# A change to a kernel

A Trainium2 kernel in raw Bass. Each change is traced through the code before it is run; then its result is given, and at the end why.

## The inputs

From the reference program:

~~~python
kernel_name = 'mk_macaron_d2_jaxref_r8_8c9dd1'
~~~

The reference program's inputs, by name, type and shape:

~~~text
L0_attn_x: float32 [4, 512, 128]
L0_attn_W_qkv: float32 [128, 3072]
L0_attn_RF: float32 [16, 64, 64]
L0_attn_W_out: float32 [1024, 128]
L0_attn_b_out: float32 [128]
L0_ffn_w_gate: float32 [16, 128]
L0_ffn_w1_e: float32 [16, 64, 128]
L0_ffn_w3_e: float32 [16, 64, 128]
L0_ffn_w2_e: float32 [16, 128, 64]
L0_ffn_w1_s: float32 [128, 128]
L0_ffn_w3_s: float32 [128, 128]
L0_ffn_w2_s: float32 [128, 128]
L1_attn_w_qkv: float32 [128, 3072]
L1_attn_w_o: float32 [1024, 128]
L1_attn_log_p: float32 [16, 1, 1]
L1_attn_log_a: float32 [16, 1, 1]
L1_attn_w1: float32 [32, 32]
L1_attn_b1: float32 [32]
L1_attn_w2: float32 [32, 16]
L1_attn_b2: float32 [16]
L1_ffn_Wg: float32 [128, 512]
L1_ffn_bg: float32 [512]
L1_ffn_Wu: float32 [128, 512]
L1_ffn_bu: float32 [512]
L1_ffn_Wd: float32 [512, 128]
L1_ffn_bd: float32 [128]
L1_ffn_Wq: float32 [128, 512]
L1_ffn_keys: float32 [4, 64, 2, 64]
L1_ffn_down_embed: float32 [512, 128]
L1_ffn_up_embed: float32 [512, 128]
~~~

## The kernel

This version passes the check below. Parts that the changes do not touch are left out, as marked.

~~~python
from contextlib import ExitStack
from concourse import bass, mybir
F32 = mybir.dt.float32
F16 = mybir.dt.float16
BF16 = mybir.dt.bfloat16
ALU = mybir.AluOpType
ACT = mybir.ActivationFunctionType
AX_X = mybir.AxisListType.X
class Lane:
    def __init__(self, sem):
        self.sem = sem
        self.items = []
        self.n = 0
    def add(self, fn, after=(), mark=True):
        self.items.append((fn, tuple(after), mark))
        if mark:
            self.n += 1
        return (self.sem, self.n)
    def issue(self, eng):
        seen = {}
        for fn, after, mark in self.items:
            for sem, value in after:
                if seen.get(sem.name, 0) < value:
                    eng.wait_ge(sem, value)
                    seen[sem.name] = value
            ins = fn(eng)
            if mark:
                ins.then_inc(self.sem, 1)
class Slot:
    def __init__(self, ap):
        self.ap = ap
        self.free = []
    def take(self):
        waits, self.free = self.free, []
        return waits
class Ring:
    def __init__(self, slots):
        self.slots = slots
        self.i = 0
    def next(self):
        s = self.slots[self.i % len(self.slots)]
        self.i += 1
        return s
def build(nc, t, out):
    with ExitStack() as ctx:
        def sb(name, shape, dt=F32):
            return ctx.enter_context(nc.sbuf_tensor(name, shape, dt))
        def sem(name):
            return ctx.enter_context(nc.semaphore(name))
        pe, act, dve, pool, sp = (Lane(sem(n)) for n in ("s_pe", "s_act", "s_dve", "s_pool", "s_sp"))
        PS = [Slot(ctx.enter_context(nc.psum_tensor(f"ps{i}", [128, 512], F32))) for i in range(8)]
# ... lines 52 to 54 left out
        idf = sb("idf", [128, 128])
        idb = sb("idb", [128, 128], BF16)
        ones = sb("ones", [128, 128])
        tri = sb("tri", [128, 4, 4])
        small = sb("small", [128, 1024])
        park = sb("park", [128, 4096])
        def half(a, n):
            return park[:, a:a + n // 2].bitcast(F16)
        wgu_h, wgu_l = half(0, 1024), half(512, 1024)
        wk_h, wk_l = half(1024, 512), half(1280, 512)
        de_h, de_l = half(1536, 512), half(1792, 512)
        wdue = park[:, 2048:3072].rearrange("p (b n) -> p b n", b=8)
        parked = nc.dram_tensor("parked", (128, 3072), F32, kind="Internal").ap()
        bgu = sb("bgu", [128, 8])
        rows = sb("rows", [1, 256])
        wa_h, wa_l = sb("wa_h", [128, 5120], F16), sb("wa_l", [128, 5120], F16)
        wo_h, wo_l = sb("wo_h", [128, 1024], F16), sb("wo_l", [128, 1024], F16)
        cs = sb("cs", [128, 2, 512])
        ws_h, ws_l = sb("ws_h", [128, 128], F16), sb("ws_l", [128, 128], F16)
        idh = sb("idh", [128, 128], F16)
        w2b = sb("w2b", [128, 64])
        b1c = sb("b1c", [128, 1])
        b2r = sb("b2r", [128, 1])
        ct_h, ct_l = sb("ct_h", [128, 640], F16), sb("ct_l", [128, 640], F16)
        pa = sb("pa", [128, 4])
        pab = sb("pab", [128, 2, 16])
        b2b = sb("b2b", [128, 16])
        reg0 = sb("reg0", [128, 8192])
        o = 0
        def r0(n, dt=F32):
            nonlocal o
            w = n if dt == F32 else n // 2
            v = reg0[:, o:o + w]
            o += w
            return v if dt == F32 else v.bitcast(dt)
        w13_h, w13_l = r0(2304, F16), r0(2304, F16)
        w2 = r0(1152).rearrange("p (b n) -> p b n", b=9)
        wg_h, wg_l = r0(16, F16), r0(16, F16)
        wq_h, wq_l = r0(1024, F16), r0(1024, F16)
        wkr_h, wkr_l = r0(1024, F16), r0(1024, F16)
        wv_h, wv_l = r0(1024, F16), r0(1024, F16)
        wout = r0(1024).rearrange("p (b n) -> p b n", b=8)
        sel = r0(1024, BF16)[0:48, :].rearrange("p (b n) -> p b n", b=8)
        assert o <= 8192
        kn = reg0[:, :].rearrange("p (h v) -> p h v", h=16)
        NW = 24608
        work = sb("work", [128, NW])
        def wk(a, n, dt=F32):
            assert a + n <= NW
            v = work[:, a:a + n]
            return v if dt == F32 else v.bitcast(dt)
        ctb = wk(23000, 1024, BF16)[0:48, :]
        def mm(o_, l, r, start, stop, after=(), mark=False):
            return pe.add(lambda e: e.matmul(o_, l, r, start=start, stop=stop), after, mark)
        def tp(o_, i_, ident, after=(), mark=False):
            return pe.add(lambda e: e.transpose(o_, i_, ident), after, mark)
        def af(o_, i_, f, after=(), **kw):
            return act.add(lambda e: e.activation(o_, i_, f, **kw), after)
        def tt(lane, o_, a, b, op, after=()):
            return lane.add(lambda e: e.tensor_tensor(o_, a, b, op), after)
        def ts(lane, o_, a, s1, s2, op0, op1=None, after=()):
            if op1 is None:
                return lane.add(lambda e: e.tensor_scalar(o_, a, s1, None, op0), after)
            return lane.add(lambda e: e.tensor_scalar(o_, a, s1, s2, op0, op1), after)
        def stt(o_, a, s, b, op0, op1, after=(), **kw):
            return dve.add(lambda e: e.scalar_tensor_tensor(out=o_, in0=a, scalar=s, in1=b, op0=op0, op1=op1, **kw),
                           after)
        def cp(lane, o_, i_, after=()):
            return lane.add(lambda e: e.tensor_copy(o_, i_), after)
        def red(o_, i_, op, after=()):
            return dve.add(lambda e: e.tensor_reduce(o_, i_, AX_X, op), after)
        def ms(lane, o_, v, after=()):
            return lane.add(lambda e: e.memset(o_, v), after)
        loads = {}
        def load(key, dst, src, after=(), lane=sp):
            if key not in loads:
                loads[key] = [sem(f"l_{key}"), 0]
            s = loads[key]
            s[1] += 16
            sm = s[0]
            lane.add(lambda e: e.dma_start(dst, src).then_inc(sm, 16), after, False)
        def got(key):
            return (loads[key][0], loads[key][1])
        xin = t["x"].rearrange("b (q p) d -> p (b q) d", p=128)
# ... lines 139 to 141 left out
        st = 14000
# ... lines 143 to 149 left out
        s_qk = wk(st + 2320, 2048).rearrange("p (b n) -> p b n", b=16)
        s_wv = wk(st + 4368, 1024)
        s_rf = wk(st + 5392, 1024).rearrange("p (b n) -> p b n", b=8)
        load("a0", s_qk, t["wqkT"])
        load("a0", s_rf, t["rf"])
        load("a0", s_wv, t["wv0"])
        load("a0", wout, t["wout"])
        s_gu = wk(st + 6416, 1024)
        s_wqT = wk(st + 7440, 512).rearrange("p (b n) -> p b n", b=4)
        s_key = wk(st + 7952, 512).rearrange("p (b n) -> p b n", b=4)
        s_de = wk(st + 8464, 512)
        load("f1", s_gu, t["wgu"])
        load("f1", s_wqT, t["wqT"])
# ... lines 163 to 166 left out
        load("f1", rows[:, :], t["rows"])
        load("a1", cs[:, :, :], t["c_rope"])
        load("a1", w2b[:, :], t["w2b"])
        load("a1", b1c[:, :], t["b1c"])
        load("a1", b2r[64:128, :], t["b2r"])
        load("a1", pa[:, 0:1], t["lp_c"])
        load("a1", pa[:, 1:2], t["la_c"])
        load("a1", pab[:, :, :], t["pab"])
        load("a1", b2b[:, :], t["b2b"])
        k_ones = ms(dve, ones[:, :], 1.0)
        k_idb = cp(dve, idb[:, :], idf[:, :], [got("id")])
        k_idh = cp(dve, idh[:, :], idf[:, :], [got("id")])
        k_idf = got("id")
        k_sel = cp(dve, sel.rearrange("p b n -> p (b n)"), wk(23000, 1024)[0:48, :], [got("cst")])
        def split(hi, lo, src, after, lane):
            a = af(hi, src, ACT.Copy, after)
            return tt(lane, lo, src, hi, ALU.subtract, [a, *after])
        k_gate = split(wg_h, wg_l, s_gate, [got("w13")], dve)
        k_w13 = split(w13_h, w13_l, s_w13, [got("w13")], dve)
        k_wv = split(wv_h, wv_l, s_wv, [got("a0")], pool)
        k_gu = split(wgu_h, wgu_l, s_gu, [got("f1")], pool)
        k_de = split(de_h, de_l, s_de, [got("f1")], pool)
        def fold(dst_h, dst_l, lefts, rights, n, after, ring):
            done = []
            for q in range(n):
# ... lines 192 to 196 left out
                h, l = dst_h[:, 512 * q:512 * q + 512], dst_l[:, 512 * q:512 * q + 512]
                a = af(h, bk.ap[:, :], ACT.Copy, [m])
                d = tt(dve, l, bk.ap[:, :], h, ALU.subtract, [a, m])
                bk.free = [d]
                done.append(d)
            return done[-1]
        mv = small[:, 0:32].rearrange("p (t s) -> p t s", s=2)
        rs = small[:, 32:96].rearrange("p (k t) -> p k t", t=16)
        bst = small[:, 96:192].rearrange("p (t s) -> p t s", s=6)
        XH = [Slot(park[:, 3072 + 512 * i:3584 + 512 * i].rearrange("p (t d) -> p t d", t=4)) for i in range(2)]
        xh_ring = Ring(XH)
        xt_free = []
        EPS = 1e-5
        def layernorm(x_ready, banks):
            nonlocal xt_free
            xt_wait, xt_free = xt_free, []
            done = []
            ring = Ring(banks)
            for c in range(4):
                r = slice(4 * c, 4 * c + 4)
                for i in range(4 * c, 4 * c + 4):
                    b = dve.add(lambda e, i=i: e.bn_stats(bst[:, i, :], x[:, i, :]), x_ready[c])
                for i in range(4 * c, 4 * c + 4):
                    a = dve.add(lambda e, i=i: e.bn_aggr(mv[:, i, :], bst[:, i, :]), [b])
                v = ts(dve, rs[:, 0, r], mv[:, r, 1], EPS, None, ALU.add, after=[a])
                s = af(rs[:, 1, r], rs[:, 0, r], ACT.Sqrt, [v])
                i0 = dve.add(lambda e, r=r: e.reciprocal(rs[:, 2, r], rs[:, 1, r]), [s])
                n1 = tt(dve, rs[:, 1, r], rs[:, 2, r], rs[:, 2, r], ALU.mult, [i0])
                n2 = tt(dve, rs[:, 1, r], rs[:, 1, r], rs[:, 0, r], ALU.mult, [n1])
                n3 = ts(dve, rs[:, 1, r], rs[:, 1, r], -0.5, 1.5, ALU.mult, ALU.add, [n2])
                n4 = tt(dve, rs[:, 2, r], rs[:, 2, r], rs[:, 1, r], ALU.mult, [n3])
                xs = xh_ring.next()
                w = xs.take()
                for j in range(4):
                    i = 4 * c + j
                    h = ts(dve, xs.ap[:, j, :], x[:, i, :], mv[:, i, 0:1], rs[:, 2, i:i + 1], ALU.subtract,
                           ALU.mult, [n4, *w])
                bk = ring.next()
                w = bk.take()
                for j in range(4):
                    m = tp(bk.ap[:, 128 * j:128 * j + 128], xs.ap[:, j, :], idf[:, :], [h, k_idf, *w], j == 3)
                xs.free = [m]
                s_ = slice(512 * c, 512 * c + 512)
                a = af(xth[:, s_], bk.ap[:, :], ACT.Copy, [m, *xt_wait])
                d = tt(dve, xtl[:, s_], bk.ap[:, :], xth[:, s_], ALU.subtract, [a, m, *xt_wait])
                bk.free = [d]
                done.append(d)
            return done
        def proj_t(o_, wh, wl, c, after, mark=True):
            s_ = slice(512 * c, 512 * c + 512)
            mm(o_, wh, xth[:, s_], True, False, after)
            mm(o_, wh, xtl[:, s_], False, False)
            return mm(o_, wl, xth[:, s_], False, True, mark=mark)
        def proj_n(o_, wh, wl, i, after, mark=True):
            s_ = slice(128 * i, 128 * i + 128)
            mm(o_, xth[:, s_], wh, True, False, after)
            mm(o_, xth[:, s_], wl, False, False)
            return mm(o_, xtl[:, s_], wh, False, True, mark=mark)
# ... lines 255 to 278 left out
        def ffn0(x_ready):
            nonlocal ct_free, xt_free
            H = [Slot(wk(4608 * i, 4608).rearrange("p (b n) -> p b n", b=9)) for i in range(2)]
            SG = Ring([Slot(wk(9216 + 512 * i, 512)) for i in range(3)])
            HU = Ring([Slot(wk(10752 + 512 * i, 512)) for i in range(3)])
            xt = layernorm(x_ready, [PS[7], PS[6]])
            G = wk(12288, 1600)
            S = G[:, 0:256].rearrange("p (t e) -> p t e", t=16)
# ... lines 287 to 367 left out
            def down(c, h_done):
                bk = PS[6]
                w = bk.take()
                for j in range(4):
                    for b_ in range(9):
                        m = mm(bk.ap[:, 128 * j:128 * j + 128], H[c % 2].ap[:, b_, 128 * j:128 * j + 128], w2[:, b_, :],
                               b_ == 0, b_ == 8, [h_done, got("w2"), *w], j == 3 and b_ == 8)
                H[c % 2].free = [m]
                xv = x[:, 4 * c:4 * c + 4, :].rearrange("p t d -> p (t d)")
                f = stt(xv, bk.ap[:, :], 0.5, xv, ALU.mult, ALU.add, [m])
                bk.free = [f]
                x_done.append([f])
                return m
# ... lines 381 to 389 left out
        def attn0(x_ready):
            nonlocal ct_free, xt_free
            PK = wk(0, 4096).rearrange("p (t n) -> p t n", t=4)
            VV = wk(4096, 4096).rearrange("p (t n) -> p t n", t=4)
            PQ = wk(8192, 4096).rearrange("p (b n) -> p b n", b=8)
            KVT = wk(12288, 1024).rearrange("p (b n) -> p b n", b=8)
            KW = wk(13312, 1024).rearrange("p (b n) -> p b n", b=8)
            KS = wk(14336, 16).rearrange("p (b n) -> p b n", b=8)
            NR = wk(14352, 64).rearrange("p (t e) -> p t e", t=4)
# ... lines 399 to 502 left out
        def ffn1(x_ready):
            nonlocal xt_free
            PT = wk(0, 8192).rearrange("p (b n) -> p b n", b=4)
            HF = [Slot(wk(8192 + 4096 * i, 4096).rearrange("p (b n) -> p b n", b=8)) for i in range(2)]
            SG = Ring([Slot(wk(16384 + 512 * i, 512)) for i in range(2)])
            SM = Ring([Slot(wk(17408 + 512 * i, 512)) for i in range(2)])
            DD = Ring([Slot(wk(18432 + 2048 * i, 2048)) for i in range(1)])
            EE = Ring([Slot(wk(20480 + 512 * i, 512)) for i in range(3)])
            PP = Ring([Slot(wk(22016 + 512 * i, 512)) for i in range(2)])
            TK = Ring([Slot(wk(23040 + 400 * i, 400)) for i in range(2)])
# ... lines 513 to 516 left out
            def back(i, pp, f):
                bk = tr.next()
                w = bk.take()
                for q in range(4):
                    m = tp(bk.ap[:, 128 * q:128 * q + 128], pp.ap[:, 128 * q:128 * q + 128], idf[:, :], [f, *w], q == 3)
                pp.free = [m]
                a = af(PT[:, :, 128 * i:128 * i + 128], bk.ap[:, :].rearrange("p (b n) -> p b n", b=4), ACT.Copy,
                       [m, *work_free])
                bk.free = [a]
                ptd.append(a)
# ... lines 527 to 617 left out
            def down(c, h_done):
                bk = PS[6]
                w = bk.take()
                for j in range(4):
                    o_ = bk.ap[:, 128 * j:128 * j + 128]
                    mm(o_, ones[0:1, :], rows[0:1, 128:256], True, False, [got("f1"), k_ones, *w])
                    for b_ in range(8):
                        m = mm(o_, HF[c % 2].ap[:, b_, 128 * j:128 * j + 128], wdue[:, b_, :], False, b_ == 7,
                               [h_done, k_fold1], j == 3 and b_ == 7)
                HF[c % 2].free = [m]
                xv = x[:, 4 * c:4 * c + 4, :].rearrange("p t d -> p (t d)")
                f = stt(xv, bk.ap[:, :], 0.5, xv, ALU.mult, ALU.add, [m])
                bk.free = [f]
                x_done.append([f])
                return m
            hd = [None] * 4
            for c in range(5):
                if c < 4:
                    hd[c] = up(c)
                if c > 0:
                    m = down(c - 1, hd[c - 1])
            xt_free = [m]
            return x_done, [m, x_done[-1][0], dh[3]]
        def tables1():
            w = [*work_free, got("a1"), got("dst")]
            dn = wk(0, 512)
            dt_ = wk(512, 640)
            tmp = wk(1152, 8192).rearrange("p (h v) -> p h v", h=16)
            kt, w1d, w1k = wk(9344, 640), wk(9984, 128), wk(10112, 128)
            z = af(pa[:, 0:2], pa[:, 0:2], ACT.Exp, w)
            z = af(pab[:, :, :], pab[:, :, :], ACT.Exp, w)
            z = af(pa[:, 0:2], pa[:, 0:2], ACT.Ln, [z], bias=1.0)
            z = af(pab[:, :, :], pab[:, :, :], ACT.Ln, [z], bias=1.0)
            a = af(kt, dt_, ACT.Ln, [z, *w], scale=pa[:, 1:2], bias=1.0)
            n0 = ts(dve, pa[:, 2:3], pa[:, 0:1], -1.0, None, ALU.mult, after=[z])
            n1 = ts(dve, pab[:, 0, :], pab[:, 0, :], -1.0, None, ALU.mult, after=[z])
            k1 = ts(dve, kt, kt, pa[:, 2:3], None, ALU.mult, after=[a, n0])
            d = tt(dve, w1k[0:64, :], w1k[0:64, :], w1d[0:64, :], ALU.subtract, w)
            h = af(ws_h[:, :], w1d, ACT.Copy, w)
            e = tt(dve, ws_l[:, :], w1d, ws_h[:, :], ALU.subtract, [h])
            done = [e]
            for bk, r in ((PS[4], slice(0, 512)), (PS[6], slice(512, 640))):
                v = bk.ap[:, 0:r.stop - r.start]
                m = mm(v, w1k[0:64, :], kt[0:64, r], True, True, [d, k1, *bk.take()], True)
                h = af(ct_h[:, r], v, ACT.Copy, [m])
                e = tt(dve, ct_l[:, r], v, ct_h[:, r], ALU.subtract, [h, m])
                bk.free = [e]
                done.append(e)
            bk = PS[5]
            m = mm(bk.ap[:, 0:1], w1d[64:128, :], b2r[64:128, :], True, True, [*w, *bk.take()], True)
            e = tt(dve, b1c[:, :], b1c[:, :], bk.ap[:, 0:1], ALU.subtract, [m])
            bk.free = [e]
            done.append(e)
            for h in range(16):
                a = af(tmp[:, h, :], dn, ACT.Ln, [z, *w], scale=pab[:, 1, h:h + 1], bias=1.0)
                k2 = ts(dve, kn[:, h, :], tmp[:, h, :], pab[:, 0, h:h + 1], b2b[:, h:h + 1], ALU.mult, ALU.add,
                        [a, n1, *reg0_free])
            return [*done, k2]
        def attn1(x_ready):
            nonlocal xt_free
            tabs = tables1()
            FA = wk(0, 8192)
            QH, QL, KH, KL = (wk(8192 + 2048 * i, 2048, F16).rearrange("p (b n) -> p b n", b=8) for i in range(4))
            vx = sb("vx", [128, 2, 2, 16, 65], F16)
            VX = [(vx[:, i, 0], vx[:, i, 1]) for i in range(2)]
            VX += [tuple(wk(16384 + 1040 * i + 520 * j, 520, F16).rearrange("p (h d) -> p h d", h=16)
                         for j in range(2)) for i in range(2)]
            TB = Ring([Slot(wk(18464 + 256 * i, 256, F16)) for i in range(4)])
            HL = Ring([Slot(v.rearrange("p (g s n) -> p g s n", g=8, s=2))
                       for v in (wk(19488, 512, F16), wk(20000, 512, F16), half(3072, 1024), half(3584, 1024))])
            GB = Ring([Slot(wk(20512 + 512 * i, 512)) for i in range(4)])
            PB = Ring([Slot(park[:, 512 * i:512 * i + 512]) for i in range(4)])
            TP = Ring([Slot(v) for v in (wk(22560, 512, F16), half(2048, 1024), half(2560, 1024))])
            mxc = wk(23072, 256).rearrange("p (h q) -> p h q", h=16)
            OO = wk(23584, 1024)
            mx = small[:, 832:848]
            rd = small[:, 848:864]
            xt = layernorm(x_ready, [PS[7], PS[6]])
            for v in VX:
                ms(dve, v[0][:, :, 64:65], 1.0, work_free)
                v1 = ms(dve, v[1][:, :, 64:65], 0.0, work_free)
            qk_ring = Ring([PS[0], PS[1]])
            tr = Ring([PS[2], PS[3]])
            gr = Ring([PS[4], PS[5]])
            pv_ring = Ring([PS[6], PS[7], PS[4], PS[5]])
            wf = [*work_free, *tabs]
            for b_ in PB.slots + HL.slots + TP.slots:
                b_.free = [*xt, *x_ready[3], *wf]
            ident = idf[:, :]
            st = {"qt": [], "vx": [], "oo": [], "mx": [], "mc": [], "v": None, "q": {}, "f": [[]] * 16}
            x_done = [[] for _ in range(4)]
            def project_qk(c, b0, b1, on):
                def step(p, off, hi, lo, b0, b1, lane):
                    n = off + 128 * p
                    m0 = proj_t(b0.ap[:, :], wa_h[:, n:n + 128], wa_l[:, n:n + 128], c, [xt[c], *k_wa, *b0.take()])
                    n += 1024
                    m1 = proj_t(b1.ap[:, :], wa_h[:, n:n + 128], wa_l[:, n:n + 128], c, b1.take())
                    ra, rb = PB.next(), PB.next()
                    a = tt(dve, ra.ap, b0.ap[:, :], cs[:, 0, :], ALU.mult, [m0, got("a1"), *ra.take()])
                    b = tt(dve, rb.ap, b1.ap[:, :], cs[:, 1, :], ALU.mult, [m1, *rb.take()])
                    b0.free = [a]
                    b1.free = [b]
                    q_ = tt(pool, ra.ap, ra.ap, rb.ap, ALU.add, [a, b])
                    rb.free = [q_]
                    h = af(hi[:, p, :], ra.ap, ACT.Copy, [q_, *st["qt"], *wf])
                    l = tt(lane, lo[:, p, :], ra.ap, hi[:, p, :], ALU.subtract, [h, q_, *st["qt"], *wf])
                    ra.free = [l]
                    st["q"][lane.sem.name] = l
                i = 0
                for p in range(8):
                    for off, hi, lo in ((0, QH, QL), (2048, KH, KL)):
                        r = (p, off, hi, lo, b0.next(), b1.next(), on[i % len(on)])
                        i += 1
                        yield lambda r=r: step(*r)
            def project_v(c):
                pr = Ring([PS[0], PS[1]])
                for j in range(4):
                    for n in range(2):
                        bk = pr.next()
                        s_ = slice(4096 + 512 * n, 4096 + 512 * n + 512)
                        m = proj_n(bk.ap[:, :], wa_h[:, s_], wa_l[:, s_], 4 * c + j, bk.take())
                        hi, lo = (v[:, 8 * n:8 * n + 8, 0:64] for v in VX[j])
                        v = bk.ap[:, :].rearrange("p (h d) -> p h d", h=8)
                        h = af(hi, v, ACT.Copy, [m, *st["vx"], *wf])
                        v_ = tt(dve, lo, v, hi, ALU.subtract, [h, m, *st["vx"], *wf])
                        bk.free = [v_]
                st["v"] = v_
            class Unit:
                pass
            def score(u, h):
                J, i0 = u.J, u.i0
                bk = qk_ring.next()
                r = slice(64 * (h % 2), 64 * (h % 2) + 64)
                qh, ql, kh, kl = QH[r, h // 2, i0:i0 + 128], QL[r, h // 2, i0:i0 + 128], KH[r, h // 2, 0:J], \
                    KL[r, h // 2, 0:J]
                mm(bk.ap[:, 0:J], ql, kh, True, False, [*st["q"].values(), *bk.take()])
                mm(bk.ap[:, 0:J], qh, kh, False, False)
                m = mm(bk.ap[:, 0:J], qh, kl, False, True, mark=True)
                u.s0 = stt(u.F[:, 0:J // 4, h, :], bk.ap[:, 0:J].rearrange("p (a b) -> p a b", b=4), 0.125,
                           kn[:, h, 512 - J:512].rearrange("p (a b) -> p a b", b=4), ALU.mult, ALU.add,
                           [m, *st["f"][h], *wf])
                bk.free = [u.s0]
                st["qt"] = [m]
            def cut(u, q):
                hl = HL.next()
                w = hl.take()
                v = u.FL[:, 512 * q:512 * q + 512].rearrange("p (g n) -> p g n", g=8)
                a = af(hl.ap[:, :, 0, :], v, ACT.Copy, [u.s0, *w])
                b = tt(pool, hl.ap[:, :, 1, :], v, hl.ap[:, :, 0, :], ALU.subtract, [a, u.s0, *w])
                return hl, b
            def turn(hl, b, k):
                tb, bk = TB.next(), tr.next()
                v = bk.ap[:, 0:256].bitcast(F16)
                w = bk.take()
                for g in range(4):
                    n = 128 * (3 - g)
                    m_ = tp(v[:, n:n + 128], hl.ap[:, 4 * k + g].rearrange("p s n -> p (s n)"), idh[:, :],
                            [b, k_idh, *w], g == 3)
                if k == 1:
                    hl.free = [m_]
                c_ = cp(dve, tb.ap, v, [m_, *tb.take()])
                bk.free = [c_]
                return tb, c_
            def sliding(tab, n):
                v = tab[:, n:n + 128]
                return bass.AP(v.tensor, v.offset, [[640, 128], [4, 4], [1, 128]])
            def hidden_mix(u, h, m):
                def out_(g):
                    bk, w, k, gb, z = m
                    n, f = 256 * k + 64 * g, 128 * (3 - g)
                    return mm(bk.ap[:, n:n + 64], gb.ap[:, f:f + 128], w2b[:, :], True, True, [z, *w], g == 3)
                m_ = hb = None
                if h:
                    q, k, tb, ready = h
                    bk = gr.next()
                    o4 = bk.ap[:, :].rearrange("p (g n) -> p g n", g=4)
                    n = 128 + u.i0 - 32 * q - 16 * k - 12
                    w = [*bk.take(), *tabs, k_idh]
                for g in range(4):
                    if h:
                        if g < 2:
                            mm(o4, idh[:, :], sliding((ct_h, ct_l)[g], n), g == 0, False, w)
                        else:
                            e = mm(bk.ap[:, :], (ws_h, ws_l)[g - 2][:, :], tb.ap, False, g == 3, [ready], g == 3)
                    if m:
                        m_ = out_(g)
                if m:
                    m[3].free = [m_]
                if h:
                    tb.free = [e]
                    gb = GB.next()
                    z = af(gb.ap, bk.ap[:, :], ACT.Gelu, [e, *gb.take()], bias=b1c[:, 0:1])
                    bk.free = [z]
                    hb = (gb, z)
                return hb, m_
            def mlp(u, fill):
                nq = 4 * (u.it + 1)
                order = list(range(nq - 4, nq)) + list(range(nq - 4))
                steps = [(q, k) for q in order for k in range(2)]
                cuts = [cut(u, q) for q in order[:2]]
                ta, hb, late, u.marks = [], [], [], []
                for n in range(len(steps) + 3):
                    if n < len(steps):
                        q, k = steps[n]
                        if k == 0 and n // 2 + 2 < len(order):
                            cuts.append(cut(u, order[n // 2 + 2]))
                        ta.append(turn(*cuts[n // 2], k))
                    h = m = None
                    if 1 <= n <= len(steps):
                        h = (*steps[n - 1], *ta[n - 1])
                    if n >= 3:
                        q, k = steps[n - 3]
                        if k == 0:
                            wb = qk_ring.next()
                            ww = wb.take()
                        m = (wb, ww, k, *hb[n - 3])
                    r, m_ = hidden_mix(u, h, m)
                    if 1 <= n and fill:
                        fill.pop(0)()
                    if r:
                        hb.append(r)
                    if n >= 3 and k == 1:
                        fv = u.FL[:, 512 * q:512 * q + 512]
                        f_ = tt(dve, fv, fv, wb.ap[:, :], ALU.add, [m_, cuts[(n - 3) // 2][1]])
                        wb.free = [f_]
                        v = fv.rearrange("p (a h b) -> p a h b", h=16, b=4)
                        if q >= nq - 4:
                            d = 32 * q - u.i0
                            f_ = pool.add(lambda e, v=v, d=d: e.affine_select(
                                out=v, in_=v, compare_op=ALU.is_ge, fill=-3.0e38, base=-d,
                                pattern=[[-4, 8], [0, 16], [-1, 4]], channel_multiplier=1), [f_])
                            u.marks.append(f_)
                        late.append((q, v, f_))
                        if len(late) > 2 and q < nq - 4 or len(late) > 4:
                            peak(late.pop(0), u)
                while fill:
                    fill.pop(0)()
                for r in late:
                    peak(r, u)
                u.marks.append(f_)
            def peak(r, u):
                q, v, f = r
                u.mc = dve.add(lambda e: e.tensor_reduce(mxc[:, :, q], v.rearrange("p a h b -> p h a b"),
                                                         mybir.AxisListType.XY, ALU.max), [f, *st["mc"]])
            def window(u, nxt):
                J, it, c = u.J, u.it, u.c
                nq = 4 * (it + 1)
                b = red(mx, mxc[:, :, 0:nq], ALU.max, [u.mc, *st["mx"]])
                st["mc"] = [b]
                b = ts(dve, mx, mx, -1.0, None, ALU.mult, after=[b])
                ex, tps = [], []
                for k in range(20):
                    if k < 16:
                        pb = PB.next()
                        e_ = af(pb.ap[:, 0:J].rearrange("p (a b) -> p a b", b=4), u.F[:, 0:J // 4, k, :], ACT.Exp,
                                [b, *u.marks, *pb.take()], bias=mx[:, k:k + 1])
                        ex.append((pb, e_))
                        st["f"][k] = [e_]
                    if 1 <= k <= 16:
                        pb, e_ = ex[k - 1]
                        bk, tb = tr.next(), TP.next()
                        w = bk.take()
                        for jt in range(it + 1):
                            m = tp(bk.ap[:, 128 * jt:128 * jt + 128], pb.ap[:, 128 * jt:128 * jt + 128], ident,
                                   [e_, *w], jt == it)
                        pb.free = [m]
                        tps.append((tb, halves(bk, tb, J, m)))
                    if nxt and 1 <= k <= 16:
                        score(nxt, k - 1)
                    if 2 <= k <= 17:
                        h = k - 2
                        tb, a = tps[h]
                        if h % 4 == 0:
                            pvb = pv_ring.next()
                            w = pvb.take()
                        o_ = pvb.ap[:, 65 * (h % 4):65 * (h % 4) + 65]
                        for jt in range(it + 1):
                            n = 128 * jt
                            vh, vl = VX[jt][0][:, h, :], VX[jt][1][:, h, :]
                            mm(o_, tb.ap[:, 512 + n:640 + n], vh, jt == 0, False, [a, st["v"], v1, *w])
                            mm(o_, tb.ap[:, n:n + 128], vh, False, False)
                            m = mm(o_, tb.ap[:, n:n + 128], vl, False, jt == it, mark=jt == it)
                        tb.free = [m]
                        if h % 4 == 3:
                            v = pvb.ap[:, 0:260].rearrange("p (h d) -> p h d", h=4)
                            r_ = rd[:, h - 3:h + 1]
                            a = dve.add(lambda e, v=v, r_=r_: e.reciprocal(r_, v[:, :, 64]), [m])
                            o2 = OO[:, 64 * (h - 3):64 * h + 64].rearrange("p (h d) -> p h d", h=4)
                            u.b = tt(dve, o2, v[:, :, 0:64], r_.unsqueeze(2).to_broadcast([128, 4, 64]),
                                     ALU.mult, [a, *st["oo"], *wf])
                            pvb.free = [u.b]
                st["mx"] = [ex[-1][1]]
                st["vx"] = [m]
            def halves(bk, tb, J, m):
                h = af(tb.ap[:, 0:J], bk.ap[:, 0:J], ACT.Copy, [m, *tb.take()])
                l = tt(dve, tb.ap[:, 512:512 + J], bk.ap[:, 0:J], tb.ap[:, 0:J], ALU.subtract, [h, m])
                bk.free = [l]
                return l
            def project_out(u):
                c, it, b = u.c, u.it, u.b
                tbs = []
                def turned(q):
                    bk, tb = tr.next(), TP.next()
                    w = bk.take()
                    for i in range(4):
                        n = 512 * q + 128 * i
                        m = tp(bk.ap[:, 128 * i:128 * i + 128], OO[:, n:n + 128], ident, [b, *w], i == 3)
                    tbs.append((tb, halves(bk, tb, 512, m)))
                    st["oo"] = [m]
                def product():
                    bk = PS[7]
                    w = bk.take()
                    o_ = bk.ap[:, 0:128]
                    for q in range(2):
                        tb, a = tbs[q]
                        for i in range(4):
                            n, r = 128 * i, slice(512 * q + 128 * i, 512 * q + 128 * i + 128)
                            mm(o_, tb.ap[:, 512 + n:640 + n], wo_h[:, r], q == 0 and i == 0, False, [a, *k_wa, *w])
                            mm(o_, tb.ap[:, n:n + 128], wo_h[:, r], False, False)
                            m = mm(o_, tb.ap[:, n:n + 128], wo_l[:, r], False, q == 1 and i == 3, mark=i == 3)
                        tb.free = [m]
                    xv = x[:, 4 * c + it, :]
                    f = tt(dve, xv, o_, xv, ALU.add, [m])
                    bk.free = [f]
                    x_done[c].append(f)
                    u.end = [m, f]
                return [lambda: turned(0), lambda: turned(1), product]
            def unit(c, it):
                u = Unit()
                u.c, u.it, u.i0, u.J = c, it, 128 * it, 128 * (it + 1)
                u.FL = FA[:, 0:16 * u.J]
                u.F = u.FL.rearrange("p (a h b) -> p a h b", h=16, b=4)
                return u
            units = [unit(c, it) for c in range(4) for it in range(4)]
            for f in project_qk(0, Ring([PS[0], PS[1]]), Ring([PS[4], PS[5]]), [dve, pool]):
                f()
            for h in range(16):
                score(units[0], h)
            project_v(0)
            fill = []
            for u, nxt in zip(units, [*units[1:], None]):
                if u.it == 3 and u.c < 3:
                    for f in project_qk(u.c + 1, Ring([PS[6]]), Ring([PS[7]]), [pool]):
                        fill += [f, lambda: None]
                mlp(u, fill)
                window(u, nxt)
                if nxt and nxt.it == 0:
                    project_v(nxt.c)
                fill = project_out(u)
            for f in fill:
                f()
            prev = u
            m_v = st["v"]
            xt_free = [m_v]
            return x_done, prev.end
        work_free, reg0_free = [], []
        k_rf = got("a0")
        fr = Ring([PS[1], PS[2]])
        fold(wq_h, wq_l, [s_qk[:, p, :] for p in range(8)], [s_rf[:, p, :] for p in range(8)], 2, [k_rf], fr)
        k_fold0 = fold(wkr_h, wkr_l, [s_qk[:, 8 + p, :] for p in range(8)], [s_rf[:, p, :] for p in range(8)], 2,
                       [k_rf], fr)
        k_fold1 = fold(wk_h, wk_l, [s_wqT[:, p, :] for p in range(4)], [s_key[:, p, :] for p in range(4)], 1,
                       [got("f1")], fr)
        xr, free = ffn0([[got(f"x{c}")] for c in range(4)])
        k_wa = []
        stage = Ring([Slot(wk(16400 + 1024 * i, 1024)) for i in range(6)])
        for i in range(5):
            s_ = stage.next()
            load(f"wa{i}", s_.ap, t["wa"][:, 1024 * i:1024 * i + 1024], [k_fold1, k_fold0, k_de, k_gu, k_wv])
            k_wa.append(split(wa_h[:, 1024 * i:1024 * i + 1024], wa_l[:, 1024 * i:1024 * i + 1024], s_.ap,
                              [got(f"wa{i}")], pool))
        s_ = stage.next()
        load("wo", s_.ap, t["wo"], [k_fold1, k_fold0, k_de, k_gu, k_wv])
        k_wa.append(split(wo_h[:, :], wo_l[:, :], s_.ap, [got("wo")], pool))
        work_free = free
        xr, free = attn0(xr)
        work_free = free
        xr, free = ffn0(xr)
        work_free = [*free, *k_wa]
        reg0_free = free
        xr, free = ffn1(xr)
        work_free = free
        load("dst", wk(0, 512), t["c_dn"], work_free)
        load("dst", wk(512, 640), t["c_dt"], work_free)
        load("dst", wk(9984, 128), t["w1d"], work_free)
        load("dst", wk(10112, 128)[0:64, :], t["w1k"], work_free)
        s_park = sem("s_park")
        sp.add(lambda e: e.dma_start(parked, park[:, 0:3072]).then_inc(s_park, 16), [k_gu, k_de, k_fold1, got("f1")],
               False)
        xr, free = attn1([[*w_, (s_park, 16)] for w_ in xr])
        work_free = free
        load("back", park[:, 0:3072], parked, [(s_park, 16), *free])
        k_gu = k_de = k_fold1 = got("back")
        xr, free = ffn1(xr)
        od = out.rearrange("b (q p) d -> p (b q) d", p=128)
        s_out = sem("s_out")
        for c in range(4):
            sp.add(lambda e, c=c: e.dma_start(od[:, 4 * c:4 * c + 4, :], x[:, 4 * c:4 * c + 4, :]).then_inc(s_out, 16),
                   xr[c], False)
        sp.add(lambda e: e.wait_ge(s_out, 64), (), False)
        block = ctx.enter_context(nc.Block())
        @block.sync
        def _(e):
            sp.issue(e)
        @block.tensor
        def _(e):
            pe.issue(e)
        @block.scalar
        def _(e):
            act.issue(e)
        @block.vector
        def _(e):
            dve.issue(e)
        @block.gpsimd
        def _(e):
            pool.issue(e)
def _layout(i):
# ... lines 1035 to 1043 left out
    def pairs(a):
        b = np.zeros((a.shape[0] // 2, 128, 128), f4)
        b[:, :64, :64] = a[0::2]
        b[:, 64:, 64:] = a[1::2]
        return b.transpose(1, 0, 2)
# ... lines 1049 to 1061 left out
    def turned(a):
        return a.reshape(128, 16, 2, 32)[:, :, ::-1].reshape(128, 1024)
# ... lines 1064 to 1066 left out
    def spaced(a):
        b = np.zeros((a.shape[0], 4, a.shape[1], 4), f4)
        for j in range(4):
            b[:, j, :, j] = a
        return b.reshape(a.shape[0] * 4, a.shape[1] * 4)
# ... lines 1072 to 1077 left out
    t["b2b"] = np.tile(g["L1_attn_b2"][None], (128, 1))
    lp, la = g["L1_attn_log_p"].reshape(16), g["L1_attn_log_a"].reshape(16)
    t["lp_c"] = np.tile(np.repeat(lp, 4), 2)[:, None]
    t["la_c"] = np.tile(np.repeat(la, 4), 2)[:, None]
    t["pab"] = np.tile(np.stack([lp, la])[None], (128, 1, 1))
# ... lines 1083 to 1086 left out
    t["c_tri"] = np.tile((q[None, :] < q[:, None]).astype(f4)[None], (128, 1, 1))
# ... lines 1088 to 1091 left out
    t["c_rope"] = np.stack([np.tile(np.cos(emb).astype(f4).T, (2, 1)),
                            np.tile((np.sin(emb).astype(f4) * sign).T, (2, 1))], axis=1)
# ... lines 1094 to 1097 left out
def kernel(**inputs):
# ... lines 1099 to 1104 left out
    for name, a in _layout(inputs).items():
        arrays[f"in_{name}_dram"] = a
        t[name] = nc.dram_tensor(f"in_{name}_dram", a.shape, _mybir.dt.from_np(a.dtype), kind="ExternalInput").ap()
    o = nc.dram_tensor("out_0_dram", (4, 512, 128), _mybir.dt.float32, kind="ExternalOutput").ap()
# ... lines 1109 to 1112 left out
~~~

## The check

Each version is built for the chip and then run in the instruction-level simulator with its race detector on. The run must end, and the outputs must be finite and agree with the reference within bounds. A version can fail by a data race, a semaphore race, a deadlock, NaN or inf, wrong values, a read of memory that it has not written, or a refusal by the build. The simulator fills memory that was never written with NaN and refuses most reads of bytes that still belong to an earlier tile.

## Change 1, to the kernel above

~~~diff
--- before.py
+++ after.py
@@ -79,6 +79,7 @@
         pa = sb("pa", [128, 4])
         pab = sb("pab", [128, 2, 16])
         b2b = sb("b2b", [128, 16])
+        scr = sb("scr", [128, 2080])
         reg0 = sb("reg0", [128, 8192])
         o = 0
         def r0(n, dt=F32):
@@ -173,6 +174,10 @@
         load("a1", pa[:, 1:2], t["la_c"])
         load("a1", pab[:, :, :], t["pab"])
         load("a1", b2b[:, :], t["b2b"])
+        load("dst", scr[:, 0:640], t["c_dt"])
+        load("dst", scr[:, 640:1152], t["c_dn"])
+        load("dst", scr[:, 1152:1280], t["w1d"])
+        load("dst", scr[0:64, 1280:1408], t["w1k"])
         k_ones = ms(dve, ones[:, :], 1.0)
         k_idb = cp(dve, idb[:, :], idf[:, :], [got("id")])
         k_idh = cp(dve, idh[:, :], idf[:, :], [got("id")])
@@ -638,17 +643,14 @@
                     m = down(c - 1, hd[c - 1])
             xt_free = [m]
             return x_done, [m, x_done[-1][0], dh[3]]
-        def tables1():
-            w = [*work_free, got("a1"), got("dst")]
-            dn = wk(0, 512)
-            dt_ = wk(512, 640)
-            tmp = wk(1152, 8192).rearrange("p (h v) -> p h v", h=16)
-            kt, w1d, w1k = wk(9344, 640), wk(9984, 128), wk(10112, 128)
+        def tables1(w):
+            w = [*w, got("a1"), got("dst")]
+            kt, dn, w1d, w1k = (scr[:, a:b] for a, b in ((0, 640), (640, 1152), (1152, 1280), (1280, 1408)))
             z = af(pa[:, 0:2], pa[:, 0:2], ACT.Exp, w)
             z = af(pab[:, :, :], pab[:, :, :], ACT.Exp, w)
             z = af(pa[:, 0:2], pa[:, 0:2], ACT.Ln, [z], bias=1.0)
             z = af(pab[:, :, :], pab[:, :, :], ACT.Ln, [z], bias=1.0)
-            a = af(kt, dt_, ACT.Ln, [z, *w], scale=pa[:, 1:2], bias=1.0)
+            a = af(kt, kt, ACT.Ln, [z, *w], scale=pa[:, 1:2], bias=1.0)
             n0 = ts(dve, pa[:, 2:3], pa[:, 0:1], -1.0, None, ALU.mult, after=[z])
             n1 = ts(dve, pab[:, 0, :], pab[:, 0, :], -1.0, None, ALU.mult, after=[z])
             k1 = ts(dve, kt, kt, pa[:, 2:3], None, ALU.mult, after=[a, n0])
@@ -669,16 +671,15 @@
             bk.free = [e]
             done.append(e)
             for h in range(16):
-                a = af(tmp[:, h, :], dn, ACT.Ln, [z, *w], scale=pab[:, 1, h:h + 1], bias=1.0)
-                k2 = ts(dve, kn[:, h, :], tmp[:, h, :], pab[:, 0, h:h + 1], b2b[:, h:h + 1], ALU.mult, ALU.add,
-                        [a, n1, *reg0_free])
+                a = af(kn[:, h, :], dn, ACT.Ln, [z, *w, *reg0_free], scale=pab[:, 1, h:h + 1], bias=1.0)
+                k2 = ts(pool, kn[:, h, :], kn[:, h, :], pab[:, 0, h:h + 1], b2b[:, h:h + 1], ALU.mult, ALU.add,
+                        [a, n1])
             return [*done, k2]
         def attn1(x_ready):
             nonlocal xt_free
-            tabs = tables1()
             FA = wk(0, 8192)
             QH, QL, KH, KL = (wk(8192 + 2048 * i, 2048, F16).rearrange("p (b n) -> p b n", b=8) for i in range(4))
-            vx = sb("vx", [128, 2, 2, 16, 65], F16)
+            vx = scr[:, :].bitcast(F16).rearrange("p (i s h d) -> p i s h d", i=2, s=2, h=16)
             VX = [(vx[:, i, 0], vx[:, i, 1]) for i in range(2)]
             VX += [tuple(wk(16384 + 1040 * i + 520 * j, 520, F16).rearrange("p (h d) -> p h d", h=16)
                          for j in range(2)) for i in range(2)]
@@ -690,6 +691,8 @@
             TP = Ring([Slot(v) for v in (wk(22560, 512, F16), half(2048, 1024), half(2560, 1024))])
             mxc = wk(23072, 256).rearrange("p (h q) -> p h q", h=16)
             OO = wk(23584, 1024)
+            dummy = small[:, 864:865]
+            z0 = [ms(dve, dummy, 0.0)]
             mx = small[:, 832:848]
             rd = small[:, 848:864]
             xt = layernorm(x_ready, [PS[7], PS[6]])
@@ -701,18 +704,18 @@
             gr = Ring([PS[4], PS[5]])
             pv_ring = Ring([PS[6], PS[7], PS[4], PS[5]])
             wf = [*work_free, *tabs]
-            for b_ in PB.slots + HL.slots + TP.slots:
+            for b_ in PB.slots + HL.slots + TP.slots + GB.slots:
                 b_.free = [*xt, *x_ready[3], *wf]
             ident = idf[:, :]
             st = {"qt": [], "vx": [], "oo": [], "mx": [], "mc": [], "v": None, "q": {}, "f": [[]] * 16}
             x_done = [[] for _ in range(4)]
-            def project_qk(c, b0, b1, on):
+            def project_qk(c, b0, b1, turning, on):
                 def step(p, off, hi, lo, b0, b1, lane):
                     n = off + 128 * p
                     m0 = proj_t(b0.ap[:, :], wa_h[:, n:n + 128], wa_l[:, n:n + 128], c, [xt[c], *k_wa, *b0.take()])
                     n += 1024
                     m1 = proj_t(b1.ap[:, :], wa_h[:, n:n + 128], wa_l[:, n:n + 128], c, b1.take())
-                    ra, rb = PB.next(), PB.next()
+                    ra, rb = turning.next(), turning.next()
                     a = tt(dve, ra.ap, b0.ap[:, :], cs[:, 0, :], ALU.mult, [m0, got("a1"), *ra.take()])
                     b = tt(dve, rb.ap, b1.ap[:, :], cs[:, 1, :], ALU.mult, [m1, *rb.take()])
                     b0.free = [a]
@@ -753,17 +756,21 @@
                 mm(bk.ap[:, 0:J], ql, kh, True, False, [*st["q"].values(), *bk.take()])
                 mm(bk.ap[:, 0:J], qh, kh, False, False)
                 m = mm(bk.ap[:, 0:J], qh, kl, False, True, mark=True)
+                u.scores.append((h, bk, m))
+                st["qt"] = [m]
+            def add_bias(u):
+                J = u.J
+                h, bk, m = u.scores.pop(0)
                 u.s0 = stt(u.F[:, 0:J // 4, h, :], bk.ap[:, 0:J].rearrange("p (a b) -> p a b", b=4), 0.125,
                            kn[:, h, 512 - J:512].rearrange("p (a b) -> p a b", b=4), ALU.mult, ALU.add,
                            [m, *st["f"][h], *wf])
                 bk.free = [u.s0]
-                st["qt"] = [m]
-            def cut(u, q):
+            def cut(u, q, lane=pool):
                 hl = HL.next()
                 w = hl.take()
                 v = u.FL[:, 512 * q:512 * q + 512].rearrange("p (g n) -> p g n", g=8)
                 a = af(hl.ap[:, :, 0, :], v, ACT.Copy, [u.s0, *w])
-                b = tt(pool, hl.ap[:, :, 1, :], v, hl.ap[:, :, 0, :], ALU.subtract, [a, u.s0, *w])
+                b = tt(lane, hl.ap[:, :, 1, :], v, hl.ap[:, :, 0, :], ALU.subtract, [a, u.s0, *w])
                 return hl, b
             def turn(hl, b, k):
                 tb, bk = TB.next(), tr.next()
@@ -810,11 +817,12 @@
                     bk.free = [z]
                     hb = (gb, z)
                 return hb, m_
-            def mlp(u, fill):
+            def mlp(u, nxt, fill):
                 nq = 4 * (u.it + 1)
                 order = list(range(nq - 4, nq)) + list(range(nq - 4))
                 steps = [(q, k) for q in order for k in range(2)]
-                cuts = [cut(u, q) for q in order[:2]]
+                cuts = [cut(u, q, lane) for q, lane in zip(order[:2], (dve, pool))]
+                af(small[:, 865:866], dummy, ACT.Gelu, z0)
                 ta, hb, late, u.marks = [], [], [], []
                 for n in range(len(steps) + 3):
                     if n < len(steps):
@@ -832,7 +840,7 @@
                             ww = wb.take()
                         m = (wb, ww, k, *hb[n - 3])
                     r, m_ = hidden_mix(u, h, m)
-                    if 1 <= n and fill:
+                    if 1 <= n and len(fill) > 1:
                         fill.pop(0)()
                     if r:
                         hb.append(r)
@@ -850,6 +858,9 @@
                         late.append((q, v, f_))
                         if len(late) > 2 and q < nq - 4 or len(late) > 4:
                             peak(late.pop(0), u)
+                af(small[:, 865:866], dummy, ACT.Exp, z0)
+                if nxt:
+                    score(nxt, 0)
                 while fill:
                     fill.pop(0)()
                 for r in late:
@@ -883,7 +894,12 @@
                         pb.free = [m]
                         tps.append((tb, halves(bk, tb, J, m)))
                     if nxt and 1 <= k <= 16:
-                        score(nxt, k - 1)
+                        if k < 16:
+                            score(nxt, k)
+                        add_bias(nxt)
+                    if k == 17:
+                        out_steps = project_out(u)
+                        out_steps.pop(0)()
                     if 2 <= k <= 17:
                         h = k - 2
                         tb, a = tps[h]
@@ -908,15 +924,17 @@
                             pvb.free = [u.b]
                 st["mx"] = [ex[-1][1]]
                 st["vx"] = [m]
+                return out_steps
             def halves(bk, tb, J, m):
                 h = af(tb.ap[:, 0:J], bk.ap[:, 0:J], ACT.Copy, [m, *tb.take()])
                 l = tt(dve, tb.ap[:, 512:512 + J], bk.ap[:, 0:J], tb.ap[:, 0:J], ALU.subtract, [h, m])
                 bk.free = [l]
                 return l
             def project_out(u):
-                c, it, b = u.c, u.it, u.b
+                c, it = u.c, u.it
                 tbs = []
                 def turned(q):
+                    b = u.b
                     bk, tb = tr.next(), TP.next()
                     w = bk.take()
                     for i in range(4):
@@ -945,25 +963,26 @@
             def unit(c, it):
                 u = Unit()
                 u.c, u.it, u.i0, u.J = c, it, 128 * it, 128 * (it + 1)
+                u.scores = []
                 u.FL = FA[:, 0:16 * u.J]
                 u.F = u.FL.rearrange("p (a h b) -> p a h b", h=16, b=4)
                 return u
             units = [unit(c, it) for c in range(4) for it in range(4)]
-            for f in project_qk(0, Ring([PS[0], PS[1]]), Ring([PS[4], PS[5]]), [dve, pool]):
+            for f in project_qk(0, Ring([PS[0], PS[1]]), Ring([PS[4], PS[5]]), Ring(PB.slots + GB.slots), [dve, pool]):
                 f()
             for h in range(16):
                 score(units[0], h)
+                add_bias(units[0])
             project_v(0)
             fill = []
             for u, nxt in zip(units, [*units[1:], None]):
                 if u.it == 3 and u.c < 3:
-                    for f in project_qk(u.c + 1, Ring([PS[6]]), Ring([PS[7]]), [pool]):
-                        fill += [f, lambda: None]
-                mlp(u, fill)
-                window(u, nxt)
+                    for f in project_qk(u.c + 1, Ring([PS[6]]), Ring([PS[7]]), PB, [pool]):
+                        fill[-1:-1] = [f, lambda: None]
+                mlp(u, nxt, fill)
+                fill = window(u, nxt)
                 if nxt and nxt.it == 0:
                     project_v(nxt.c)
-                fill = project_out(u)
             for f in fill:
                 f()
             prev = u
@@ -995,12 +1014,9 @@
         xr, free = ffn0(xr)
         work_free = [*free, *k_wa]
         reg0_free = free
+        tabs = tables1([])
         xr, free = ffn1(xr)
         work_free = free
-        load("dst", wk(0, 512), t["c_dn"], work_free)
-        load("dst", wk(512, 640), t["c_dt"], work_free)
-        load("dst", wk(9984, 128), t["w1d"], work_free)
-        load("dst", wk(10112, 128)[0:64, :], t["w1k"], work_free)
         s_park = sem("s_park")
         sp.add(lambda e: e.dma_start(parked, park[:, 0:3072]).then_inc(s_park, 16), [k_gu, k_de, k_fold1, got("f1")],
                False)
~~~

### Trace

1. The diff, in order.
 - `scr` [128,2080] F32 is added.
 - Four `dst` loads into `scr` move to the start on SP.
 - `tables1(w)` works in `scr`. It forms `kn` in place: Ln on Act, then mult/add on Pool.
 - `vx` becomes an F16 view of `scr`.
 - `dummy`/`z0` use `small` column 864.
 - GB slots get an initial `free`, and `project_qk` takes a ring `turning`.
 - `score` is split into `score` and `add_bias`, and banks PS0/PS1 are held in between.
 - The first `cut` runs on DVE.
 - `mlp` gets table-warming activations, keeps one fill item back, and issues `score(nxt, 0)`.
 - `window` runs `turned(0)` at k = 17, and `project_out` reads `u.b` late.
 - `tables1([])` runs before the first `ffn1`, and the late `dst` loads go.

2. Space and shapes. `vx` held 2·2·16·65 = 4160 F16 = 8320 bytes per partition. `scr` is 2080·4 = 8320 bytes. The sum is unchanged, and the rearrange gives (2,2,16,65) exactly.

3. Is every word of `scr` written before it is read? The loads fill 0:640, 640:1152 and 1152:1280 on all partitions, and 1280:1408 on partitions 0–63. `w1k` is used only as `w1k[0:64, :]`. `got("dst")` stands at 64 when `tables1` is called, and all four loads precede it, so the wait means all four are complete. The DMA page of the Trainium skill warns about a shared semaphore read at an intermediate count; here only the full total is awaited.

4. Who still reads `scr` when `vx` is written? The copies in `project_v` wait on `wf`, which holds `tabs`. That list contains the `e` after the b1c matmul, both ct tokens and the last `k2`, which waits for Act's last read of `dn`. The memsets of column 64 wait only on `work_free`. Can a memset hit `dn` while Act reads it? `work_free` is then ffn1's `[m, x_done[-1][0], dh[3]]`. DVE's own layernorm in that ffn1 waits on Act's Sqrt and Copy, which are queued behind all sixteen Ln of `tables1`. PE reads of `kt` and `w1d` precede ffn1's `m` on PE. DVE's own reads precede `x_done`. All old readers are ordered.

5. `kn` now overwrites `reg0` before the first ffn1. Does ffn1 need reg0? The second ffn1 call runs after `kn` has replaced reg0 in the old code too, so ffn1 takes nothing from there. The same argument covers `ct_h`, `ws_h`, `pa` and `b1c`. Earlier readers belong to ffn0/attn0, whose bodies are partly left out. The first `kn` write on Act waits on `reg0_free = free`, ffn0's returned list. The printed reader (`w2` in `down`) is on PE. The contents of ffn0's `free` are not printed and are not guessed at.

6. Legality and order of the new table operations. Pool's `tensor_scalar` has SBUF operands only, with [128,1] pointer scalars of one dtype. It waits for `a` on Act and for `n1`, which negates `pab[:, 0, :]`. Act's Ln reads `pab[:, 1, h]`, a different row. `b2b` is covered through `a`, which waits on `a1`. PS4, PS6 and PS5 are taken and freed around their use, and ffn1 takes them afterwards. `add_bias` waits on `wf`, whose `k2` is the last Pool operation.

7. Removing the late loads also frees SP. The copy `parked <- park[:, 0:3072]` no longer stands behind loads waiting on ffn1, so it may run early. Are its bytes final? It waits on `k_gu`, `k_de`, `k_fold1` and `got("f1")`, which cover the printed writes of the split halves. The writer of `wdue` is among the omitted lines 163–166; the f1 wait is the printed guard. Later writers in `attn1` are PB and TP, whose first `free` carries `x_ready[3]` and hence `(s_park, 16)`.

8. Ring(PB.slots + GB.slots): 16 steps take 32 slots over 8, four rounds. `ra.free=[l]` and `rb.free=[q_]` are set before each reuse. GB's first Gelu takes those tokens through `gb.take()`. GB's initial list includes `wf`, so ffn1's old use of work 20512.. is over.

9. Split score: can a bank be taken twice with empty `free`? At the end of `mlp`, `score(nxt,0)` takes bank A. k=1: `score` 1 takes B, then `add_bias` 0 frees A. k=2: `score` 2 takes A with `[s0]`, then `add_bias` 1 frees B. k=15: `score` 15, `add_bias` 14. k=16: only `add_bias` 15. The last `wb` has `free=[f_]` set before `score(nxt,0)`, and nothing between uses `qk_ring`. `project_v` comes after the window, with both banks freed.

10. Does `add_bias` overwrite F too soon? At k it writes head k−1, and `st["f"][k-1]` was set at k−1 by the Exp. The column of head h is a·64 + 4h + b whatever J is, so units agree on the layout.

11. Chunk change: does `score(nxt,0)` read Q/K before they are projected? For it = 3, fill is `[turned1, product]`, and 16 pairs go in before the last entry, making 34. nq = 16 gives 32 steps, so n runs 0..34 with up to 34 pops at n ≥ 1. Pops stop when one entry remains, after 33. All sixteen `f` are issued, and only `product` is left. `st["q"]` then names the last Pool token. The overwrite of QH/KH waits on `st["qt"]`, the m of score 15 for the current unit, issued at k=15 of the previous window.

12. `turned(0)` at k=17 precedes PV of head 15, so `u.b` dates from head 11 (k=13). The transposes read OO[0:512], heads 0–7, which suffices. TP has three slots: heads 13, 14, 15. `TP.next()` yields head 13's slot, freed at k=15; `turned(1)` then gets head 14's, freed at k=16. Head 15's write of OO[768:1024] waits on `st["oo"]`, turned(0)'s PE token, which follows the previous unit's `turned(1)` on PE. `turned(1)` reads `u.b` after it is final. `product` is drained before the next window, so its TP slots have tokens.

13. `window` ends with `st["vx"] = [m]`. Does the nested `turned` clobber `m`? It has its own local, so `m` stays the PV token of head 15. The last unit's leftover fill runs after the loop and sets `u.end`.

14. The first cut on DVE returns a DVE token that PE awaits in `turn`. The dummy Gelu/Exp read column 864 after `z0` and write 865, which nothing printed reads; `mx` and `rd` end at 864. Omitted uses of `small` are unseen.

15. Deadlock: every `after` list holds only tokens of operations already emitted, including `turned(0)` and `score(nxt,0)`, and queues issue in emission order. No cycle can form.

16. Weighing. No fault follows from the printed lines. The riskiest new access is the column-64 memset of `vx` over table data still in `scr`, closed by `work_free` and ffn1's DVE waits on later Act work. Remaining doubt lies in ffn0's unprinted `free` and the unseen uses of `small`. The forecast is that the version passes.

Verdict before the run: it passes the check (chance of passing: 86 in 100).

### Result

The version passed the check.

## Why change 1 passed

A near version failed with a data race:

~~~text
RaceCondition: Single-core race (core 0)
WRITE(park) without proper synchronization with prior op READ(park) which is PE instruction #10450, but this WRITE is only synchronized with PE instructions through #10447.
Prior Instruction I-12511 :  PE Matmult out=[dt.float32@ps7_set:[[512, 128], [1, 128]]] in=[dt.float16@wo_l_set:[[1024, 128], [1, 128]], dt.float16@park_set+5120:[[8192, 128], [1, 128]]] start_tensor_calc=False stop_tensor_calc=False tile_size=(128, 128) tile_position=(0, 0) 
[cut]
~~~

From that version to this one:

~~~diff
--- before.py
+++ after.py
@@ -898,5 +898,5 @@
                             score(nxt, k)
                         add_bias(nxt)
-                    if k == 14:
+                    if k == 17:
                         out_steps = project_out(u)
                         out_steps.pop(0)()
~~~

The tightest place is `turned(0)` moved into `window`. `TP` has three slots, and a slot taken twice with no new `free` is unguarded. At `k == 17` all 16 heads have taken a slot. A unit takes 18 slots, a multiple of 3, so the indices repeat in every unit: `turned(0)` is index 16, slot 1; `turned(1)` is index 17, slot 2. Both live until `product`, in different slots. Slot 1 was freed by head 13's PV at k = 15, slot 2 by head 14's at k = 16.

At `k == 14`, `turned(0)` takes index 14, slot 2, and heads 14 and 15 take indices 15 and 16. `turned(1)` at index 17 again gets slot 2, whose `free` is still empty. Its write waits only on its own transposes.

The message fits: fp16 offset 5120 in `park` is `half(2560, 1024)`, slot 2. #10450 multiplies it with `wo_l` into ps7. If #10447 is the last transpose of `turned(1)`, then #10450 is the third matmul of `product`. That adjacency occurs when the leftover `fill` of the last unit runs, so the last unit is likely. The writer is cut, but is likely a `halves` write of `turned(1)`.

The deciding rule, from the code: `take()` hands out each free list once.

On a chip. No chip run of this version is shown, and a pass in the simulator leaves that open.

The trace in hindsight. The forecast was right. Step 12 decided it: it gives `turned(0)` head 13's slot and `turned(1)` head 14's, recounted as slots 1 and 2. Step 4 leans on a layernorm inside ffn1 whose call is not printed; the printed `xt = layernorm(x_ready, [PS[7], PS[6]])` in `attn1`, ahead of the memsets, gives the same order. Step 5 shows that ffn1 reads nothing from reg0, but whether ffn1 writes there or in the tables lies in left-out lines. Step 7 guesses where `wdue` is loaded. The pass settles these doubts, the unprinted `free` of ffn0 and the omitted uses of `small`, for the simulator.

To carry over. When a step that takes a ring slot is moved earlier among other takers, recount the take indices modulo the ring's length up to the last reader. Two buffers that are both read later must not land on one slot whose free list was already taken.
